# A change to a kernel

A Trainium2 kernel in raw Bass. Each change is traced through the code before it is run; then its result is given, and at the end why.

## The inputs

From the reference program:

~~~python
kernel_name = 'mk_conv_attn_hybrid_d2_conv_nchw256_r4_ddac19'
~~~

The reference program's inputs, by name, type and shape:

~~~text
x: float32 [4, 64, 56, 56]
L0_conv_w1c: float32 [32, 64]
L0_conv_b1c: float32 [32]
L0_conv_w2c: float32 [32, 64]
L0_conv_b2c: float32 [32]
L0_conv_w3c: float32 [64, 64]
L0_conv_b3c: float32 [64]
L0_conv_bn1_g: float32 [32]
L0_conv_bn1_b: float32 [32]
L0_conv_bn1_m: float32 [32]
L0_conv_bn1_v: float32 [32]
L0_conv_cw1: float32 [32, 32]
L0_conv_bn2_g: float32 [32]
L0_conv_bn2_b: float32 [32]
L0_conv_bn2_m: float32 [32]
L0_conv_bn2_v: float32 [32]
L0_conv_cw2: float32 [8, 32]
L0_conv_cw2_b: float32 [8]
L1_attn_att_w: float32 [192]
L1_attn_z_w: float32 [64, 128]
L1_attn_z_b: float32 [64]
L1_attn_r_w: float32 [64, 128]
L1_attn_r_b: float32 [64]
L1_attn_f_w: float32 [64, 128]
L1_attn_f_b: float32 [64]
L1_ffn_Wg: float32 [64, 8]
L1_ffn_bg: float32 [8]
L1_ffn_W1: float32 [8, 64, 256]
L1_ffn_b1: float32 [8, 256]
L1_ffn_W2: float32 [8, 256, 64]
L1_ffn_b2: float32 [8, 64]
~~~

## The kernel

This version passes the check below. Parts that the changes do not touch are left out, as marked.

~~~python
from contextlib import ExitStack
import numpy as np
import concourse.bass as bass
from concourse import mybir
F32 = mybir.dt.float32
F16 = mybir.dt.float16
ALU = mybir.AluOpType
ACT = mybir.ActivationFunctionType
AX = mybir.AxisListType
B, C, H, W = 4, 64, 56, 56
PIX = H * W
PAIRS = B // 2
K, PAD = 7, 3
HP, WP = H + 2 * PAD, W + 2 * PAD
CR = 32
NH, SP = 8, 8
NQ = 4
ROWS = 8
CH = ROWS * W
NCH = H // ROWS
STEPS = 2 * K
# ... lines 22 to 25 left out
BANK = 512
EPS = 1e-5
def taps(j):
    return j // 2, NQ * (j % 2), NQ if j % 2 == 0 else K - NQ
# ... lines 30 to 35 left out
CONV_COLS, CONV_N = columns([
    ("w1", PAIRS * 128), ("w2", PAIRS * 128), ("w3", 2 * PAIRS * 128), ("cw1", 128), ("cw2", 32),
    ("pair_mean", 128), ("tap_in", 32), ("rot1", 128), ("rot2", 128), ("tap_sum_all", 128),
# ... lines 39 to 42 left out
def conv_prepare(nc, x, consts, tok_c, cst, tok, x1, x2p, x3st, x3_dram, x3_sent):
    with ExitStack() as ctx:
        def sb(name, shape, dt=F32):
            return ctx.enter_context(nc.sbuf_tensor(name, shape, dt))
        def sem(name):
            return ctx.enter_context(nc.semaphore(name))
# ... lines 49 to 57 left out
        half = sb("cp_half", [128, 2])
# ... lines 59 to 80 left out
        def mat(name, i=0, n=128):
            a = CONV_COLS[name][0] + i * n
            return cst[:, a:a + n]
        with nc.Block() as block:
# ... lines 85 to 98 left out
            def _(pool):
                pool.wait_ge(var_ready, 1)
                pool.tensor_tensor(bnv[:, :], bnv[:, :], half[:, :], ALU.pow).then_inc(rstd_ready, 1)
                pool.wait_ge(var_ready, 2)
                pool.tensor_tensor(rstd[:, :], var[:, :], half[:, :], ALU.pow).then_inc(rstd_ready, 1)
            @block.vector
            def _(v):
# ... lines 106 to 111 left out
                v.tensor_copy(half[:, 0:1], vec("mhalf"))
                v.tensor_copy(half[:, 1:2], vec("mhalf"))
# ... lines 114 to 116 left out
                link(v.tensor_tensor(tmp[:, 0:1], vec("g1"), bnv[:, 0:1], ALU.mult))
                link(v.tensor_tensor(tmp[:, 1:2], vec("g2"), bnv[:, 1:2], ALU.mult))
                link(v.tensor_tensor(tmp[:, 2:3], vec("b1"), vec("m1"), ALU.subtract))
                link(v.scalar_tensor_tensor(out=tmp[:, 2:3], in0=tmp[:, 2:3], scalar=tmp[:, 0:1],
                                            in1=vec("t1"), op0=ALU.mult, op1=ALU.add))
                link(v.tensor_tensor(tmp[:, 3:4], vec("b2"), tmp[:, 0:1], ALU.mult))
                link(v.tensor_tensor(vec("m2"), vec("m2"), tmp[:, 1:2], ALU.mult))
                link(v.tensor_tensor(vec("t2"), vec("t2"), vec("m2"), ALU.subtract))
                v.tensor_scalar(cwt[:, :], mat("cw1"), tmp[:, 1:2], None, ALU.mult).then_inc(bn_ready, 1)
                v.wait_ge(cw_turned, 1)
                v.tensor_copy(mat("cw1"), psx[:, 1, 0, 0:128]).then_inc(cw_copied, 1)
# ... lines 128 to 134 left out
                link(v.tensor_tensor(mom[:, :, 0], mv[:, :, 0], mv[:, :, 0], ALU.mult))
# ... lines 136 to 139 left out
                link(v.tensor_tensor(var[:, :], gm[:, :, 0], gm[:, :, 0], ALU.mult))
# ... lines 141 to 143 left out
                for t in range(PAIRS):
                    v.tensor_scalar(xn[:, t, :], xin[:, t, :], gm[:, t, 0:1], rstd[:, t:t + 1],
                                    ALU.subtract, ALU.mult).then_inc(xn_ready, 1)
# ... lines 147 to 161 left out
            def _(act):
# ... lines 163 to 165 left out
                for k in range(NCH):
# ... lines 167 to 171 left out
                    act.activation(x2v[:, rows, PAD:PAD + W], ps[:, 1, :].rearrange("p (r c) -> p r c", c=W),
                                   ACT.Identity, bias=tmp[:, 3:4], scale=tmp[:, 0:1]).then_inc(evac_done, 1)
                    for s in range(2):
                        x3v = x3st[:, s, 0:PADDED].rearrange("p (r c) -> p r c", c=WP)
                        act.activation(x3v[:, rows, PAD:PAD + W],
                                       ps[:, 2 + s, :].rearrange("p (r c) -> p r c", c=W), ACT.Identity,
                                       bias=vec("b3b" if s else "b3a")).then_inc(evac_done, 1)
            @block.tensor
            def _(pe):
                pe.wait_ge(c_in, 16)
                pe.wait_ge(bn_ready, 1)
                pe.transpose(psx[:, 1, 0, 0:128], cwt[:, :], mat("ident")).then_inc(cw_turned, 1)
                pe.wait_ge(moments, 1)
                pe.matmul(psx[:, 0, 0, 0:4], mat("pair_mean"), mom[:, :, :].rearrange("p t m -> p (t m)"),
                          start=True, stop=True).then_inc(grouped, 1)
                for k in range(NCH):
# ... lines 188 to 191 left out
                    for o, name, i in ((0, "w1", 0), (1, "w2", 0), (2, "w3", 0), (3, "w3", PAIRS)):
                        for t in range(PAIRS):
# ... lines 194 to 196 left out
                            ins = pe.matmul(psx[part, k % 2, o, 0:CH], mat(name, i + t)[:, part],
                                            xn[:, t, k * CH:(k + 1) * CH], start=True, stop=True,
                                            tile_position=(0, 64 * t))
                    ins.then_inc(conv_done, 1)
def conv_main(nc, x, cst, front, win, x3_dram, x3_sent, conv_out, tres_in, last_in, early_added):
    with ExitStack() as ctx:
# ... lines 203 to 206 left out
        def sem(name):
            return ctx.enter_context(nc.semaphore(name))
        QCH = CH // NQ
        EXT = QCH // 2
        ND, RING = 3, 18
        diff = sb("cm_diff", [128, ND, NQ, CH])
        hid = sb("cm_hid", [128, 2, B, CH])
        lg = sb("cm_lg", [128, RING, CH])
        prod = sb("cm_prod", [128, 2, NQ, CH + EXT])
        top = sb("cm_top", [128, 2, CH])
        topb = sb("cm_topb", [128, CH])
        rden_q = sb("cm_rden_q", [128, 2, EXT])
        rden_d = sb("cm_rden_d", [128, NQ, QCH])
        rden = sb("cm_rden", [128, CH])
        cout = sb("cm_cout", [128, 2, CH])
        ps_hid = psum("cm_ps_hid", [128, B, BANK])
        ps_lg = psum("cm_ps_lg", [128, BANK])
        ps_acc = psum("cm_ps_acc", [128, 2, BANK])
        ps_ev = psum("cm_ps_ev", [128, BANK])
        sub_done = sem("cm_sub_done")
        relu_done = sem("cm_relu_done")
        hid_done = sem("cm_hid_done")
# ... lines 229 to 235 left out
        ev_done = sem("cm_ev_done")
        ext_done = sem("cm_ext_done")
        win_in = [sem(f"cm_win_in{a}") for a in range(2)]
        prod_done = sem("cm_prod_done")
        acc_done = sem("cm_acc_done")
        acc_out = sem("cm_acc_out")
        rden_done = sem("cm_rden_done")
        rden_placed = sem("cm_rden_placed")
        wide_done = sem("cm_wide_done")
        wide_out = sem("cm_wide_out")
        out_done = sem("cm_out_done")
        out_sent = sem("cm_out_sent")
# ... lines 248 to 259 stand in the diff
        def vec(name):
            a = CONV_COLS["vec"][0] + VEC[name]
            return cst[:, a:a + 1]
        def step_at(T, d):
# ... lines 264 to 291 stand in the diff
            return win[:, c % 2, 4 * hs:4 * hs + 4, dy * WP:(dy + ROWS) * WP] \
                .rearrange("p s (r c) -> p s r c", c=WP)[:, :, :, x0:x0 + W]
        def lane_bias(s):
            return vec("cw2b" if taps(s % STEPS)[2] == NQ else "cw2b3")
        tres, xa = tokens_of_front(front), second_window(win)
        with nc.Block() as block:
            @block.sync
            def _(sp):
# ... lines 300 to 303 left out
                for i in range(NCH + 2):
                    if i < NCH:
                        if i >= 2:
                            sp.wait_ge(prod_done, (i - 1) * 2 * STEPS)
                        for b in range(B):
                            src = bass.AP(tensor=x3_dram.tensor, offset=b * NH * SP * STAGE + i * (ROWS * WP),
                                          ap=[[1, NQ], [SP * STAGE, NH], [STAGE, SP], [1, WIN]])
                            sp.dma_start(win[32 * b:32 * b + 32, i % 2, :, :], src).then_inc(win_in[i % 2], 16)
                    if i >= 2:
                        c = i - 2
                        sp.wait_ge(out_done, c + 1)
                        for r in range(4):
                            dst = bass.AP(tensor=conv_out.tensor, offset=r * PIX + c * CH,
                                          ap=[[C * PIX, B], [SP * PIX, NH], [4 * PIX, 2], [1, CH]])
                            sp.dma_start(dst, cout[32 * r:32 * r + 32, :, :]).then_inc(out_sent, 16)
                        sp.wait_ge(out_sent, (c + 1) * 64)
                    if i == NCH:
                        sp.wait_ge(sub_done, N)
                        sp.wait_ge(hid_done, N)
                        sp.wait_ge(prod_done, (NCH - 1) * 2 * STEPS)
# ... lines 324 to 330 left out
            def _(pool):
                def sub(s):
                    c, k = divmod(s, STEPS)
                    dy, x0, n = taps(k)
                    if s >= ND:
                        pool.wait_ge(hid_done, s - ND + 1)
                    a = bass.AP(tensor=front, offset=c * CH, ap=[[PIX + PADDED, 128], [0, n], [1, CH]])
                    b = bass.AP(tensor=front, offset=c * (ROWS * WP) + PIX + dy * WP + x0,
                                ap=[[PIX + PADDED, 128], [1, n], [WP, ROWS], [1, W]])
                    pool.tensor_tensor(diff[:, s % ND, 0:n, :].rearrange("p n (r c) -> p n r c", c=W),
                                       a.rearrange("p n (r c) -> p n r c", c=W), b, ALU.subtract).then_inc(sub_done, 1)
                def shift(s):
                    c, k = divmod(s, STEPS)
                    if k == 0:
                        pool.wait_ge(top_done, 2 * c + 2)
# ... lines 346 to 367 stand in the diff
                    pool.tensor_tensor(tres[:, t, early], tres[:, t, early], xa[:, t, early],
                                       ALU.add).then_inc(early_added, 1)
            @block.vector
            def _(v):
                def running(s):
                    c, k = divmod(s, STEPS)
                    v.wait_ge(logit_out, s + 1)
# ... lines 375 to 383 left out
                def across(c, turn):
                    v.wait_ge(rot_done, 2 * c + turn + 1)
                    if turn == 1 and c >= 1:
                        v.wait_ge(shift_done, c * STEPS)
                    v.tensor_tensor(topb[:, :] if turn else top[:, c % 2, :], ps_lg[:, 0:CH], top[:, c % 2, :],
                                    ALU.max).then_inc(top_done, 1)
                def product(s, hs):
                    c, k = divmod(s, STEPS)
                    if by_pool(s, hs):
                        return
# ... lines 394 to 402 stand in the diff
                v.memset(rden_d[:, :, :], 0.0).then_inc(lanes_done, 1)
                for T in TURNS:
                    c = chunk_at(T, MUL_D)
                    if c is not None:
                        v.wait_ge(wide_out, c + 1)
                        v.tensor_tensor(cout[:, :, :], cout[:, :, :],
                                        rden[:, :].unsqueeze(1).broadcast_to([128, 2, CH]),
                                        ALU.mult).then_inc(out_done, 1)
                    c = chunk_at(T, WIDE_D)
                    if c is not None:
                        v.wait_ge(acc_out, c + 1)
                        v.reciprocal(rden_q[:, :, :], rden_q[:, :, :]).then_inc(rden_done, 1)
                    if step_at(T, 2) is not None:
                        running(T - 2)
                    if step_at(T, SUM_D) is not None:
                        product(T - SUM_D, 0)
                    for turn, d in ((1, SECOND_TURN), (0, FIRST_TURN)):
# ... lines 420 to 427 stand in the diff
                    n = taps(s % STEPS)[2]
                    act.wait_ge(sub_done, s + 1)
                    act.activation(diff[:, s % ND, 0:n, :], diff[:, s % ND, 0:n, :], ACT.Relu).then_inc(relu_done, 1)
                def hidden(s):
                    n = 32 * taps(s % STEPS)[2]
                    act.wait_ge(hid_done, s + 1)
                    if s >= 2:
                        act.wait_ge(logit_done, s - 1)
                    act.activation(hid[0:n, s % 2, :, :], ps_hid[0:n, :, 0:CH], ACT.Relu,
                                   bias=vec("t2")[0:n]).then_inc(hrelu_done, 1)
                def logits(s):
                    act.wait_ge(logit_done, s + 1)
                    act.activation(lg[:, s % RING, :], ps_lg[:, 0:CH], ACT.Identity,
                                   bias=lane_bias(s)).then_inc(logit_out, 1)
# ... lines 442 to 459 stand in the diff
                        act.wait_ge(out_sent, c * 64)
                    act.copy(rden_q[:, :, :], ps_acc[:, :, CH:CH + EXT])
                    act.copy(cout[:, :, :], ps_acc[:, :, 0:CH]).then_inc(acc_out, 1)
                def place(c):
                    act.wait_ge(rden_done, c + 1)
                    if c == 0:
                        act.wait_ge(lanes_done, 2)
                    else:
                        act.wait_ge(wide_done, c)
                    for q in range(NQ):
                        part = slice(32 * q, 32 * q + 32)
                        ins = act.copy(rden_d[part, q, :], rden_q[part, :, :].rearrange("p h n -> p (h n)"))
                    ins.then_inc(rden_placed, 1)
                def widened(c):
                    act.wait_ge(wide_done, c + 1)
                    if c >= 1:
# ... lines 476 to 489 stand in the diff
                    if c is not None:
                        widened(c)
                    c = chunk_at(T, OUT_D)
                    if c is not None:
# ... lines 494 to 499 stand in the diff
                    n = taps(s % STEPS)[2]
                    if s >= 1:
                        pe.wait_ge(hrelu_done, s)
                    pe.wait_ge(relu_done, s + 1)
                    for q in range(n):
                        for b in range(B):
                            rows = slice(32 * b, 32 * b + 32)
                            ins = pe.matmul(ps_hid[32 * q:32 * q + 32, b, 0:CH], mat("cw1")[rows, 32 * b:32 * b + 32],
                                            diff[rows, s % ND, q, :], start=True, stop=True,
                                            tile_position=(32 * b, 32 * q))
                    ins.then_inc(hid_done, 1)
                def logits(s):
                    c, k = divmod(s, STEPS)
# ... lines 513 to 519 left out
                    for b in range(B):
                        ins = pe.matmul(ps_lg[32 * b:32 * b + 32, 0:CH], mat("cw2", 32), hid[:, s % 2, b, :],
                                        start=True, stop=True, tile_position=(0, 32 * b))
                    ins.then_inc(logit_done, 1)
                def rotate(c, turn):
                    pe.wait_ge(run_done, min(N, (c + 1) * STEPS + turn))
                    if turn == 1:
                        pe.wait_ge(top_done, 2 * c + 1)
                    pe.matmul(ps_lg[:, 0:CH], mat("rot1" if turn else "rot2"), top[:, c % 2, :], start=True,
                              stop=True).then_inc(rot_done, 1)
                def widen(c, T):
                    pe.wait_ge(run_done, min(N, T - 1))
                    pe.wait_ge(rden_placed, c + 1)
                    pe.matmul(ps_lg[:, 0:CH], mat("tap_sum_all"), rden_d[:, :, :].rearrange("p q n -> p (q n)"),
                              start=True, stop=True).then_inc(wide_done, 1)
# ... lines 535 to 557 stand in the diff
                        if c is not None:
                            rotate(c, turn)
                    c = chunk_at(T, WIDE_D)
                    if c is not None:
# ... lines 562 to 569 stand in the diff
GROUP = 4
NG = -(-NT // GROUP)
E, HID = 8, 256
HT = E * HID // 128
EP = E // 2
BACK = 13
TOK_COLS, TOK_N = columns([
# ... lines 577 to 591 left out
def attention(nc, tok, tres, xa, xhat, xT, xs, vh, vl, wa, attn, early_added, last_in, t1_dram, in_t, rden_dram):
    with ExitStack() as ctx:
# ... lines 594 to 597 left out
        def sem(name):
            return ctx.enter_context(nc.semaphore(name))
        QT = 4
        HALF_KEYS = (NT - 1) // 2 * TT
        KEYS = HALF_KEYS // 4
        PARTS = 8
# ... lines 604 to 619 left out
        rden = sb("at_rden", [128, CH])
# ... lines 621 to 677 left out
        def mat(name, i=0, n=128):
            a = TOK_COLS[name][0] + i * n
            return tok[:, a:a + n]
# ... lines 681 to 685 left out
        def prob_of(s):
            return prob_last[:, :].unsqueeze(1) if s == SL - 1 else prob[:, s % NP, :, :]
        def steps(eng, body):
            assert NCH % 2 == 1
            for b in range(B):
                body(b, 0, b * NCH, b % 2)
                body(b, 1, b * NCH + 1, (b + 1) % 2)
                with eng.Fori(0, (NCH - 3) // 2) as pair:
# ... lines 694 to 704 left out
        def rough_range(b, q):
            if b == B:
                return range(0)
            first = QT * PARTS
            per = (MAXIMA - first) // (NCH - 1)
            return range(first + per * (q - 1) if q else 0, first + per * q)
        def top_tiles(q):
            first = -(-q * CH // TT)
            return range(first, min(NT, -(-(q + 1) * CH // TT)))
# ... lines 714 to 735 left out
        def group_columns(g):
            tiles = group_tiles(g)
            return slice(tiles[0] * TT, tiles[0] * TT + sum(tile_tokens(n) for n in tiles))
        def first_bank(k):
            return ps_s[:, k % 4 // 2, k % 2, 0:CH]
        with nc.Block() as block:
            @block.sync
            def _(sp):
# ... lines 744 to 747 left out
                def stack(t):
# ... lines 749 to 759 left out
                    for i in range(2):
                        b = 2 * t + i
                        for half in range(2):
                            keys = slice(half * HALF_KEYS, (half + 1) * HALF_KEYS)
                            sp.dma_start(xs[64 * half:64 * half + C - 1, b, 0:HALF_KEYS],
                                         hi[t][64 * i:64 * i + C - 1, keys]).then_inc(spread[b], 16)
                            sp.dma_start(xs[64 * half:64 * half + 64, b, HALF_KEYS:2 * HALF_KEYS],
# ... lines 767 to 778 left out
                def denominators(m, k, n):
                    sp.wait_ge(sums_out, n + 1)
                    for a in range(2):
                        sp.dma_start(halves[:, a, :],
                                     stage[64 * a + C - 1:64 * a + C, n % 2, :]
                                     .rearrange("p (a n) -> p a n", n=DN)).then_inc(gathered, 16)
                    sp.dma_start(moved_half[sum_rows(m), n % 2, :],
                                 stage[sum_rows(m + 1), n % 2, :]).then_inc(half_in, 16)
                    sp.wait_ge(inverted, n + 1)
                    sp.dma_start(rden_dram.rearrange("o (a n) -> (o a) n", n=DN), den[:, :]).then_inc(rden_sent, 16)
                    sp.wait_ge(rden_sent, (n + 1) * 16)
                    if n > 0:
                        sp.wait_ge(divided, n + 2)
                    sp.dma_start(rden[:, :], rden_dram.broadcast_to([128, CH])).then_inc(rden_in, 16)
                stack(0)
                for i in range(B * NCH):
                    if i >= 2:
                        denominators(*divmod(i - 2, NCH), i - 2)
# ... lines 797 to 802 left out
                for i in range(B * NCH - 2, B * NCH):
                    denominators(*divmod(i, NCH), i)
# ... lines 805 to 807 left out
            def _(pool):
# ... lines 809 to 818 left out
                def finish(m, k, n, par):
# ... lines 820 to 826 left out
                    pool.tensor_tensor(at, at, rden[sum_rows(m), :], ALU.mult).then_inc(divided, 1)
# ... lines 828 to 832 left out
            def _(pe):
                def turn(t, g):
# ... lines 835 to 840 left out
                    for n in group_tiles(g):
                        w = tile_tokens(n)
                        ins = pe.matmul(turn_bank(t, g)[0:w, (n % GROUP) * 128:(n % GROUP) * 128 + 128],
                                        tres[:, t, n * TT:n * TT + w], mat("centre"), start=True, stop=True)
                    ins.then_inc(turned, 1)
                def turn_back(t, g):
# ... lines 847 to 849 left out
                    elif g >= 2:
                        pe.wait_ge(back_out, t * NG + g - 1)
                    for n in group_tiles(g):
                        w = tile_tokens(n)
                        ins = pe.transpose(back_bank(t, g)[:, (n % GROUP) * TT:(n % GROUP) * TT + w],
                                           xT[0:w, t, n, :], mat("ident")[0:w, 0:w])
                    ins.then_inc(back, 1)
                def project(b, k, bank):
                    image = slice(64 * (b % 2), 64 * (b % 2) + 64)
                    for copy in range(2):
                        ins = pe.matmul(bank[64 * copy:64 * copy + 64, :], proj[image, :], xhat[image, b // 2, columns_of(k)],
                                        start=True, stop=True, tile_position=(64 * (b % 2), 64 * copy))
                    ins.then_inc(v_done, 1)
                def rough_scores(b, q, i, j):
                    e = rough_range(b, q)[j]
                    a, part = divmod(e, PARTS)
                    kb, half = divmod(part, 2)
                    if j >= RB:
                        pe.wait_ge(rough_max, b * MAXIMA + e - RB + 1)
                    elif j == TURN_BANK and i > 0:
                        pe.wait_ge(top_half, i)
                    elif j == PROJECT_BANK and i > 0 and before(b, q, 1)[0] < B - 1:
                        pe.wait_ge(vl_done, i + NCH)
                    w = query_rows(a)
                    rows = slice(64 * half, 64 * half + 64)
                    queries = vh[rows, b, a * TT:a * TT + w]
                    ins = pe.matmul(ps_m[0:w, j % RB, 0:KEYS], queries, xs[rows, b, kb * KEYS:(kb + 1) * KEYS],
                                    start=True, stop=True, tile_position=(64 * half, 0))
                    if part == PARTS - 2:
                        ins = pe.matmul(ps_m[0:w, j % RB, KEYS:KEYS + LAST], queries, xs[rows, b, 2 * HALF_KEYS:PIX],
                                        start=True, stop=True, tile_position=(64 * half, 0))
                    ins.then_inc(rough_done, 1)
                def scores(m, k, n, par, s, part):
# ... lines 883 to 885 left out
                    if s == SL - 1:
                        half = vl if part else vh
                        ins = pe.matmul(bank[0:LAST, 0, :], xs[:, m, 2 * HALF_KEYS:PIX], half[:, m, columns_of(k)],
                                        start=(part == 0), stop=(part == 1))
                    else:
                        for h, half in enumerate((vh, vl)):
                            for a in range(2):
                                rows = slice(64 * a, 64 * a + 64)
                                at = part * HALF_KEYS + s * TT
                                ins = pe.matmul(bank[:, a, :], xs[rows, m, at:at + TT], half[rows, m, columns_of(k)],
                                                start=(part + h == 0), stop=(part + h == 2), tile_position=(64 * a, 0))
                    if part == 1:
                        ins.then_inc(score_done, 1)
                def sums(m, n, s, a):
                    if a == 0:
                        if s == 0 and isinstance(n, int) and n == 0:
                            pe.wait_ge(prob_zero, 1)
                        elif s == 0:
                            pe.wait_ge(sums_out, n)
                        pe.wait_ge(exp_done, n * SL + s + 1)
                    t = tiles(s)[a]
                    i = m % 2
                    ins = pe.matmul(ps_a[64 * a:64 * a + 64, 0:CH], xT[:, m // 2, t, 64 * i:64 * i + 64],
                                    prob_of(s)[:, a, :], start=(s == 0), stop=(s + a == SL - 1), tile_position=(0, 64 * a))
                    if a == len(tiles(s)) - 1:
                        ins.then_inc(sum_done, 1)
                pe.matmul(ps_s[:, 0, 0, 0:3 * C], mat("drop"), mat("wa", 0, 3 * C), start=True, stop=True)
                pe.matmul(ps_s[:, 0, 1, 0:1], mat("drop"), vec("wb"), start=True, stop=True).then_inc(folded, 1)
# ... lines 914 to 926 left out
                def body(b, q, i, par):
# ... lines 928 to 938 left out
                    for s in range(SL):
                        if attend and s >= LAG + 1 and (s % 2 == 1 or s == SL - 1):
                            for back in range(s - LAG - s % 2, s - LAG + 1):
                                for a in range(len(tiles(back))):
                                    sums(m, i - 1, back, a)
# ... lines 944 to 961 left out
                        if b < B and s == turn_at(q):
                            count = len(top_tiles(q))
                            pe.wait_ge(top_done, i + 1)
                            pe.transpose(ps_m[0:count, TURN_BANK, 0:TT], mtop[:, 0:count],
                                         mat("ident")).then_inc(top_turned, 1)
# ... lines 967 to 974 left out
            def _(act):
# ... lines 976 to 979 left out
                def body(b, q, i, par):
# ... lines 981 to 983 left out
                    for s in range(SL):
                        if step != (0, 0):
# ... lines 986 to 995 left out
                            act.activation(prob_of(s)[0:w, 0:a, :], ps_s[0:w, (s + 1 - par) % 2, 0:a, 0:CH],
                                           ACT.Exp).then_inc(exp_done, 1)
# ... lines 998 to 1037 left out
            def _(v):
# ... lines 1039 to 1063 left out
                def normalize(t, g):
                    at = by_row(xT[:, t, :, :], g)
                    v.wait_ge(rstd_done, t * NG + g + 1)
                    v.tensor_tensor(at, at, rstd[0:group_rows(g), t, rows(g)].unsqueeze(2).broadcast_to(list(at.shape)),
                                    ALU.mult).then_inc(normed, 1)
# ... lines 1069 to 1074 left out
                def second_half(t):
                    v.wait_ge(hi_done, NG + t)
                    v.scalar_tensor_tensor(out=lo[t], in0=xhat[:, t, :], scalar=vec("keep"), in1=hi[t],
                                           op0=ALU.mult, op1=ALU.subtract).then_inc(split, 1)
# ... lines 1079 to 1109 left out
                def invert(n):
# ... lines 1111 to 1113 left out
                    v.reciprocal(den[:, :], den[:, :]).then_inc(inverted, 1)
                def body(b, q, i, par):
# ... lines 1116 to 1137 left out
                    if b < B:
# ... lines 1139 to 1145 left out
                        v.tensor_scalar(mrow[0:count, :], ps_m[0:count, TURN_BANK, 0:TT], -1.0, None,
                                        ALU.mult).then_inc(top_half, 1)
# ... lines 1148 to 1150 left out
                last = B * NCH - 1
                block_out(last, last % 2)
                invert(last)
def gates_and_experts(nc, tok, ffn_c, wa, xhat, xT, attn, tres, in_t, t1_dram, out):
    with ExitStack() as ctx:
        def sb(name, shape, dt=F32):
            return ctx.enter_context(nc.sbuf_tensor(name, shape, dt))
        def sem(name):
            return ctx.enter_context(nc.semaphore(name))
        R = NT * 2
# ... lines 1161 to 1177 left out
        lg = sb("ge_lg", [128, R, E])
# ... lines 1179 to 1256 left out
        def mat(name, i=0, n=128):
            cols, tile = (FFN_COLS, ffn) if name in FFN_COLS else (TOK_COLS, tok)
            a = cols[name][0] + i * n
            return tile[:, a:a + n]
# ... lines 1261 to 1284 left out
        with nc.Block() as block:
# ... lines 1286 to 1309 left out
            def _(pe):
                def gate_input(n):
# ... lines 1312 to 1318 left out
                    for i in range(2):
                        part = slice(64 * i, 64 * i + 64)
                        ins = pe.matmul(gate_bank(n)[part, 0:CH], mat("wx", 2 * j + i, C)[part, :],
                                        xhat[part, t, columns_of(k)], start=True, stop=False,
                                        tile_position=(64 * i, 64 * i))
                    ins.then_inc(input_done, 1)
                def gate_sums(n):
                    (t, k), j = divmod(n // 3, NCH), n % 3
                    pe.wait_ge(input_done, n + 1)
                    for i in range(2):
                        part = slice(64 * i, 64 * i + 64)
                        other = slice(64 - 64 * i, 128 - 64 * i)
                        ins = pe.matmul(gate_bank(n)[part, 0:CH], wa[other, j * C:(j + 1) * C],
                                        attn[other, 2 * t + 1, columns_of(k)], start=False, stop=True,
                                        tile_position=(64 - 64 * i, 64 * i))
# ... lines 1334 to 1468 left out
                def fold(b, u):
                    i = b % 2
                    pe.wait_ge(sum_done, u * 3 + 3)
                    pe.matmul(ps_t[64 * i:64 * i + 64, 0:CH], mat("fold", 0, C), total[:, 1, :], start=True,
                              stop=True, tile_position=(0, 64 * i)).then_inc(total_done, 1)
# ... lines 1474 to 1482 left out
            def _(act):
# ... lines 1484 to 1519 left out
                for i in range(FRONT):
# ... lines 1521 to 1527 left out
                    if i == 4:
                        act.wait_ge(ffn_in, 16)
                        act.copy(w1h[:, :], mat("w1", 0, E * HID)).then_inc(cast, 1)
                    if i == 5:
                        act.copy(spread16[:, :], mat("spread", 0, 2 * EP * 128)).then_inc(cast, 1)
# ... lines 1533 to 1551 left out
                def body(b, k, u, before):
                    for j in range(HT):
# ... lines 1554 to 1557 left out
                        act.activation(hid[:, j % NHB, :], hidden_bank(j)[:, 0:CH], ACT.Gelu,
                                       bias=mat("b1", n, 1)).then_inc(gelu_done, 1)
# ... lines 1560 to 1564 left out
            def _(v):
# ... lines 1566 to 1570 left out
                def residual_of_gates(t, k):
# ... lines 1572 to 1579 left out
                    v.scalar_tensor_tensor(out=tres[:, t, at], in0=r, scalar=0.5, in1=tres[:, t, at],
                                           op0=ALU.mult, op1=ALU.add).then_inc(used, 1)
# ... lines 1582 to 1591 left out
                def normalize(t, g):
                    at = by_row(xT[:, t, :, :], g)
                    v.wait_ge(rstd_done, t * NG + g + 1)
                    v.tensor_tensor(at, at, rstd[0:group_rows(g), rows_of(g)].unsqueeze(2).broadcast_to(list(at.shape)),
                                    ALU.mult).then_inc(normed, 1)
# ... lines 1597 to 1626 left out
                def weights(t):
# ... lines 1628 to 1632 left out
                    v.tensor_tensor(lg[:, :, :], one1[:, :, :], eq[:, :, :], ALU.add).then_inc(w_done, 1)
# ... lines 1634 to 1641 left out
                for i in range(FRONT):
# ... lines 1643 to 1650 left out
                    if i == BACK_D + 1:
                        v.wait_ge(cast, 1)
                        v.tensor_tensor(w1l[:, :], mat("w1", 0, E * HID), w1h[:, :], ALU.subtract).then_inc(w1l_done, 1)
# ... lines 1654 to 1698 left out
                def body(b, k, u, before):
                    for ep in range(EP):
# ... lines 1701 to 1710 left out
                        v.scalar_tensor_tensor(out=part[:, ep, :], in0=out_bank(b, k, ep)[:, 0:CH], scalar=mat("b2", ep, 1),
                                               in1=wide[:, :], op0=ALU.add,
                                               op1=ALU.mult).then_inc(part_done, 1)
# ... lines 1714 to 1816 left out
def build(nc, x, conv_c, tok_c, ffn_c, out):
# ... lines 1818 to 1821 left out
    with ExitStack() as whole:
# ... lines 1823 to 1844 left out
        with nc.sbuf_tensor("attn", [128, B, PIX], F32) as attn:
            with nc.sbuf_tensor("vh", [128, B, PIX], F16) as vh, nc.sbuf_tensor("vl", [128, B, PIX], F16) as vl:
# ... lines 1847 to 1911 left out
~~~

## The check

Each version is built for the chip and then run in the instruction-level simulator with its race detector on. The run must end, and the outputs must be finite and agree with the reference within bounds. A version can fail by a data race, a semaphore race, a deadlock, NaN or inf, wrong values, a read of memory that it has not written, or a refusal by the build. The simulator fills memory that was never written with NaN and refuses most reads of bytes that still belong to an earlier tile. The race detector takes semaphore waits and drains, with what follows from them, as order. Queue order serves between TensorE's matmuls and transposes, except in the row-tile case below; on another engine it does not order a compute instruction's write after an earlier compute instruction's read, whatever the distance. It also counts as data races, when nothing orders them, two engines on one PSUM bank and 32-partition quadrant, reads included; two matmuls from different row tiles of one tiling mode into one bank and quadrant; and two Pool instructions in which different Q7 cores both read or both write the same 16 partitions, the cores being counted from each operand's start partition. A wait on an engine's compute instruction covers its earlier compute instructions. Most reads of SBUF or PSUM bytes last written under another tensor's name are refused, padding included.

## Change 1, to the kernel above

~~~diff
--- before.py
+++ after.py
@@ -248,12 +248,15 @@
         lanes_done = sem("cm_lanes_done")
         flat_ev_done = sem("cm_flat_ev_done")
         pool_prod_done = sem("cm_pool_prod_done")
+        den_done = sem("cm_den_done")
+        last_rden_done = sem("cm_last_rden_done")
         N = NCH * STEPS
         SHIFT_D, SUM_D = 17, 18
         LAST = STEPS - 1
         FIRST_TURN, SECOND_TURN = LAST + 2, LAST + 3
         OUT_D, WIDE_D, MUL_D = LAST + SUM_D + 1, LAST + SUM_D + 2, LAST + SUM_D + 3
-        TURNS = range(-1, N - STEPS + MUL_D + 1)
+        POOL_LATE, AHEAD = 2, 2
+        TURNS = range(-1, N + SUM_D + POOL_LATE + 1)
         def mat(name, n=128):
             a = CONV_COLS[name][0]
             return cst[:, a:a + n]
@@ -264,28 +267,30 @@
             return T - d if 0 <= T - d < N else None
         def chunk_at(T, d):
             c, k = divmod(T - d, STEPS)
-            return c if k == 0 and 0 <= c < NCH else None
+            return c if k == 0 and 0 <= c < (NCH - 1 if d in (OUT_D, WIDE_D, MUL_D) else NCH) else None
         D0 = N - STEPS
-        SHIFTS_AHEAD = 6
-        spare = diff[:, :, :, :].rearrange("p d q n -> p (d q n)")[:, 0:2 * NQ * (CH + EXT)] \
+        spare = diff[:, :, :, :].rearrange("p d q n -> p (d q n)")[:, 0:2 * NQ * CH] \
             .rearrange("p (h q n) -> p h q n", h=2, q=NQ)
         def by_pool(s, hs):
-            return s >= D0 and (2 * (s - D0) + hs) % 3 == 1
-        def pool_halves(s, hs):
-            return sum(by_pool(t, h) for t in range(D0, N) for h in range(2) if (t, h) <= (s, hs))
-        def vector_halves(s, hs):
-            return 2 * s + hs + 1 - pool_halves(s, hs)
-        def halves_of(s):
-            return spare if s >= D0 and (s - D0) % 2 == 0 else prod
+            return s >= D0 and (s - D0) % 2 == 0 and hs == 1
+        def drain_turn(s, hs):
+            return s + SUM_D + hs + (POOL_LATE if by_pool(s, hs) else 0)
+        last_halves = sorted(((s, hs) for s in range(D0, N) for hs in range(2)),
+                             key=lambda half: (drain_turn(*half), by_pool(*half), -half[1]))
+        pool_halves = [half for half in last_halves if by_pool(*half)]
+        vector_halves = [half for half in last_halves if not by_pool(*half)]
+        def summed(half):
+            return 2 * D0 + last_halves.index(half) + 1
         def wide_ev(s):
             return ps_hid[:, s % B, 0:CH] if s >= D0 else ps_ev[:, 0:CH]
-        def halves_free(eng, s, hs):
-            if s == D0:
-                eng.wait_ge(hid_done, N)
-            elif s > D0:
-                eng.wait_ge(acc_done, 2 * (s - 2) + hs + 1)
-            elif s >= 1:
-                eng.wait_ge(acc_done, 2 * (s - 1) + hs + 1)
+        def product_of(s, hs):
+            if s < D0:
+                return prod[:, hs, :, 0:CH]
+            if by_pool(s, hs):
+                return spare[:, pool_halves.index((s, hs)) % 2, :, :]
+            return prod[:, vector_halves.index((s, hs)) % 2, :, 0:CH]
+        def products_ready(s, hs):
+            return 2 * D0 + vector_halves.index((s, hs)) + 1 if s >= D0 else 2 * s + hs + 1
         def window_of(s, hs):
             c, k = divmod(s, STEPS)
             dy, x0, _ = taps(k)
@@ -346,22 +351,25 @@
                     pool.tensor_tensor(lg[:, s % RING, :], lg[:, s % RING, :], topb[:, :],
                                        ALU.subtract).then_inc(shift_done, 1)
                 def product(s, hs):
-                    c = s // STEPS
+                    c, n = s // STEPS, pool_halves.index((s, hs))
                     pool.wait_ge(win_in[c % 2], 64 * (c // 2 + 1))
-                    pool.wait_ge(flat_ev_done, pool_halves(s, hs))
-                    halves_free(pool, s, hs)
+                    pool.wait_ge(flat_ev_done, s - D0 + 1)
+                    if n >= 2:
+                        pool.wait_ge(acc_done, summed(pool_halves[n - 2]))
+                    else:
+                        pool.wait_ge(hid_done, N)
                     ev = lg[:, s % RING, :].unsqueeze(1).broadcast_to([128, 4, CH])
-                    pool.tensor_tensor(halves_of(s)[:, hs, :, 0:CH].rearrange("p s (r c) -> p s r c", c=W),
+                    pool.tensor_tensor(product_of(s, hs).rearrange("p s (r c) -> p s r c", c=W),
                                        ev.rearrange("p s (r c) -> p s r c", c=W), window_of(s, hs),
                                        ALU.mult).then_inc(pool_prod_done, 1)
-                for T in range(-1, N + SHIFT_D + SHIFTS_AHEAD):
+                ahead = 6
+                for T in range(-1, N + SHIFT_D + ahead):
                     if step_at(T, -1) is not None:
                         sub(T + 1)
                     if step_at(T, SHIFT_D) is not None:
                         shift(T - SHIFT_D)
-                    for hs in range(2):
-                        if by_pool(T - SHIFT_D - SHIFTS_AHEAD, hs):
-                            product(T - SHIFT_D - SHIFTS_AHEAD, hs)
+                    if by_pool(T - SHIFT_D - ahead, 1):
+                        product(T - SHIFT_D - ahead, 1)
                 early = slice(0, PIX - CH)
                 for t in range(PAIRS):
                     pool.wait_ge(tres_in[t], 32)
@@ -394,9 +402,15 @@
                     if k == 0 and hs == 0:
                         v.wait_ge(win_in[c % 2], 64 * (c // 2 + 1))
                     v.wait_ge(ev_done, s + 1)
-                    halves_free(v, s, hs)
+                    n = vector_halves.index((s, hs)) if s >= D0 else None
+                    if s >= D0 and n >= 2:
+                        v.wait_ge(acc_done, summed(vector_halves[n - 2]))
+                    elif s >= D0:
+                        v.wait_ge(acc_done, 2 * (D0 - 1) + n + 1)
+                    elif s >= 1:
+                        v.wait_ge(acc_done, 2 * (s - 1) + hs + 1)
                     ev = wide_ev(s).unsqueeze(1).broadcast_to([128, 4, CH])
-                    v.tensor_tensor(halves_of(s)[:, hs, :, 0:CH].rearrange("p s (r c) -> p s r c", c=W),
+                    v.tensor_tensor(product_of(s, hs).rearrange("p s (r c) -> p s r c", c=W),
                                     ev.rearrange("p s (r c) -> p s r c", c=W), window_of(s, hs),
                                     ALU.mult).then_inc(prod_done, 1)
                 v.memset(hid[96:128, 1, :, :], 0.0).then_inc(lanes_done, 1)
@@ -420,8 +434,17 @@
                         c = chunk_at(T, d)
                         if c is not None:
                             across(c, turn)
+                    if T == N - 1 + SUM_D:
+                        v.wait_ge(den_done, STEPS)
+                        v.wait_ge(out_done, NCH - 1)
+                        v.reciprocal(rden[:, :], ps_ev[:, 0:CH]).then_inc(last_rden_done, 1)
                     if step_at(T, SUM_D) is not None:
                         product(T - SUM_D, 1)
+                v.wait_ge(acc_done, 2 * N)
+                v.wait_ge(out_sent, (NCH - 1) * 64)
+                v.wait_ge(last_rden_done, 1)
+                v.tensor_tensor(cout[:, :, :], ps_acc[:, :, 0:CH], rden[:, :].unsqueeze(1).broadcast_to([128, 2, CH]),
+                                ALU.mult).then_inc(out_done, 1)
             @block.scalar
             def _(act):
                 def front_relu(s):
@@ -442,18 +465,19 @@
                 def exp_wide(s):
                     act.wait_ge(shift_done, s + 1)
                     if s >= D0 + B:
-                        act.wait_ge(prod_done, vector_halves(s - B, 1))
+                        act.wait_ge(prod_done, products_ready(s - B, 1 if (s - D0) % 2 else 0))
                     elif 1 <= s < D0:
                         act.wait_ge(prod_done, 2 * s)
                     act.activation(wide_ev(s), lg[:, s % RING, :], ACT.Exp).then_inc(ev_done, 1)
+                def exp_flat(s):
+                    act.wait_ge(ev_done, s + 1)
+                    act.activation(lg[:, s % RING, :], lg[:, s % RING, :], ACT.Exp).then_inc(flat_ev_done, 1)
                 def exp_ext(s):
-                    halves_free(act, s, 1)
-                    act.activation(halves_of(s)[:, :, :, CH:CH + EXT],
+                    if s >= 1:
+                        act.wait_ge(acc_done, 2 * s)
+                    act.activation(prod[:, :, :, CH:CH + EXT],
                                    lg[:, s % RING, :].rearrange("p (r h n) -> p h r n", h=2, n=EXT),
                                    ACT.Exp).then_inc(ext_done, 1)
-                    if by_pool(s, 0) or by_pool(s, 1):
-                        act.wait_ge(ext_done, s + 1)
-                        act.activation(lg[:, s % RING, :], lg[:, s % RING, :], ACT.Exp).then_inc(flat_ev_done, 1)
                 def sums_out(c):
                     act.wait_ge(acc_done, (c + 1) * 2 * STEPS)
                     if c >= 1:
@@ -476,14 +500,14 @@
                         act.wait_ge(out_done, c)
                     act.copy(rden[:, :], ps_lg[:, 0:CH]).then_inc(wide_out, 1)
                 for T in TURNS:
-                    if step_at(T, SUM_D) is not None:
+                    if step_at(T, SUM_D) is not None and T - SUM_D < D0:
                         exp_wide(T - SUM_D)
                     if step_at(T, -1) is not None:
                         front_relu(T + 1)
                     c = chunk_at(T, WIDE_D)
                     if c is not None:
                         place(c)
-                    if step_at(T, SUM_D) is not None:
+                    if step_at(T, SUM_D) is not None and T - SUM_D < D0:
                         exp_ext(T - SUM_D)
                     if step_at(T, 0) is not None:
                         hidden(T)
@@ -494,6 +518,9 @@
                         sums_out(c)
                     if step_at(T, 1) is not None:
                         logits(T - 1)
+                    if step_at(T, SUM_D - AHEAD) is not None and T - SUM_D + AHEAD >= D0:
+                        exp_wide(T - SUM_D + AHEAD)
+                        exp_flat(T - SUM_D + AHEAD)
             @block.tensor
             def _(pe):
                 def hidden(s):
@@ -535,23 +562,35 @@
                     pe.wait_ge(wide_out, c + 1)
                 def sums(s, hs):
                     c, k = divmod(s, STEPS)
-                    if hs == 0:
-                        if k == 0 and c >= 1:
-                            pe.wait_ge(acc_out, c)
+                    if k == 0 and hs == 0 and c >= 1:
+                        pe.wait_ge(acc_out, c)
+                    if by_pool(s, hs):
+                        pe.wait_ge(pool_prod_done, pool_halves.index((s, hs)) + 1)
+                    else:
+                        pe.wait_ge(prod_done, products_ready(s, hs))
+                    if s < D0:
                         pe.wait_ge(ext_done, s + 1)
-                    if by_pool(s, hs):
-                        pe.wait_ge(pool_prod_done, pool_halves(s, hs))
+                        first, last = k == 0, k == STEPS - 1
                     else:
-                        pe.wait_ge(prod_done, vector_halves(s, hs))
+                        same = [half for half in last_halves if half[1] == hs]
+                        first, last = (s, hs) == same[0], (s, hs) == same[-1]
                     for r in range(4):
-                        ins = pe.matmul(ps_acc[32 * r:32 * r + 32, hs, 0:CH + EXT], mat("tap_in", 32),
-                                        halves_of(s)[:, hs, r, :], start=(k == 0), stop=(k == STEPS - 1),
-                                        tile_position=(0, 32 * r))
+                        moving, n = (prod[:, hs, r, :], CH + EXT) if s < D0 else (product_of(s, hs)[:, r, :], CH)
+                        ins = pe.matmul(ps_acc[32 * r:32 * r + 32, hs, 0:n], mat("tap_in", 32), moving,
+                                        start=first, stop=last, tile_position=(0, 32 * r))
                     ins.then_inc(acc_done, 1)
+                def denominators(s):
+                    if s == D0:
+                        pe.wait_ge(prod_done, 2 * D0)
+                    pe.wait_ge(flat_ev_done, s - D0 + 1)
+                    for r in range(4):
+                        ins = pe.matmul(ps_ev[32 * r:32 * r + 32, 0:CH], mat("tap_in", 32), lg[:, s % RING, :],
+                                        start=(s == D0), stop=(s == N - 1), tile_position=(0, 32 * r))
+                    ins.then_inc(den_done, 1)
                 for T in TURNS:
                     if step_at(T, 0) is not None:
                         hidden(T)
-                    if step_at(T, SUM_D + 1) is not None:
+                    if step_at(T, SUM_D + 1) is not None and T - SUM_D - 1 < D0:
                         sums(T - SUM_D - 1, 1)
                     for turn, d in ((1, SECOND_TURN), (0, FIRST_TURN)):
                         c = chunk_at(T, d)
@@ -562,8 +601,13 @@
                         widen(c, T)
                     if step_at(T, 1) is not None:
                         logits(T - 1)
-                    if step_at(T, SUM_D) is not None:
+                    if step_at(T, SUM_D) is not None and T - SUM_D < D0:
                         sums(T - SUM_D, 0)
+                    for s, hs in last_halves:
+                        if drain_turn(s, hs) == T:
+                            sums(s, hs)
+                    if step_at(T, SUM_D) is not None and T - SUM_D >= D0:
+                        denominators(T - SUM_D)
 TT = 128
 NT = -(-PIX // TT)
 LAST = PIX - (NT - 1) * TT
~~~

### Trace

1. The diff, hunk by hunk.
 - Semaphores `den_done` and `last_rden_done` are added. `TURNS` gets a new end, and `POOL_LATE, AHEAD = 2, 2` appears.
 - Index helpers: `chunk_at` drops the last chunk for OUT/WIDE/MUL. `spare`, `by_pool`, `drain_turn`, `last_halves`, `product_of` and `products_ready` cover the last chunk's products in `diff` and `prod`.
 - Pool: `product` takes only hs = 1 of even last-chunk steps, with waits on `flat_ev_done`, `acc_done` and `hid_done`.
 - Vector: `product` has new reuse waits. A reciprocal of `ps_ev` and a final multiply from `ps_acc` are added.
 - Scalar: `exp_flat` is split out and `exp_ext` stops at D0. For s >= D0, `exp_wide` and `exp_flat` move to the end of turn s + SUM_D - AHEAD.
 - Tensor: `sums` follows `last_halves`, and `denominators` accumulates into `ps_ev`.

2. Constants. STEPS = 14, NCH = 7, N = 98, D0 = 84, SUM_D = 18, FIRST_TURN = 15, SECOND_TURN = 16, OUT_D = 32, WIDE_D = 33, MUL_D = 34. `TURNS` is -1..118. The largest `drain_turn` is (96,1): 96 + 18 + 1 + 2 = 117, inside the range.

3. The order of the last halves. Turn 102 has (84,0) and turn 103 has (85,0). Turn 104 has (85,1), (86,0), and turn 105 has (87,0), then pool half (84,1). The end is turn 115 with (97,0), (94,1), turn 116 with (97,1) and turn 117 with (96,1). TensorE issues in list order, so `summed` gives 169 for (84,0), 170 for (85,0), 171 for (85,1), 172 for (86,0), 173 for (87,0) and 174 for (84,1). `sums(83, 1)` is issued in turn 102 ahead of the drain and brings 168. The counts agree.

4. Does Vector's issue order match `vector_halves`? Vector issues (84,0); (85,0), (85,1); (86,0); (87,0), (87,1). The list has the same order, so indices 0..5 match. Slot reuse: n = 0 waits for 167, which is `sums(83,0)` on slot 0. n = 1 waits for 168, and n = 2 waits for 169, the read of (84,0) in slot 0. `v.wait_ge(acc_done, summed(vector_halves[n - 2]))` closes the reuse of `prod`.

5. PSUM groups. For hs = 0 the first is (84,0) and the last (97,0). For hs = 1 the first is (85,1) and the last (96,1). Each matmul writes one quadrant of one `ps_acc` bank, and the start flag falls on the first issued. `pe.wait_ge(acc_out, c)` with c = 6 precedes both, and `sums_out(5)` supplies it in Scalar turn 5*14 + 32 = 102. The grouping itself is sound.

6. May `exp_wide(84)` write `ps_hid` bank 0 in turn 100? Scalar's `hidden(97)` is issued in turn 97 and `logits(97)` in turn 98 with `act.wait_ge(logit_done, s + 1)` = 98. TensorE's `hidden(97)` writes are complete because `act.wait_ge(hid_done, s + 1)` required 98. Scalar's read in `hidden(97)` is ordered if TensorE `logits` waits on `hrelu_done`; that line is left out. Nothing printed shows a fault here.

7. Can `shift_done` reach 85 while Scalar stands in turn 100? `shift(84)` needs `top_done` 14, from Vector `across(6, 1)` in turn 84 + 16 = 100. That needs TensorE `rotate(6, 1)` in turn 100, which needs `run_done` 98. `running(97)` is in Vector turn 99 and uses `logit_out` 98, from Scalar turn 98. Vector reaches `across` after `product(82, 0)`, which needs `ev_done` 83. Scalar issued `exp_wide(82)` at the head of turn 100, so this is met. `exp_wide(84)` can therefore execute.

8. The `ev_done` counts around the seam, by hand. Scalar's loop has two sites:
 - `if step_at(T, SUM_D) is not None and T - SUM_D < D0: exp_wide(T - SUM_D)` at the head of the turn;
 - `if step_at(T, SUM_D - AHEAD) is not None and T - SUM_D + AHEAD >= D0:` with `exp_wide(T - SUM_D + AHEAD)` and `exp_flat(T - SUM_D + AHEAD)` at its end.
 Turn 99: the head issues `exp_wide(81)`, bringing `ev_done` to 82. The end has T - 16 = 83 < 84, so nothing is issued.
 Turn 100: the head issues `exp_wide(82)`, bringing 83. The end has T - 16 = 84, so `exp_wide(84)` is issued and brings 84. Then `exp_flat(84)` is issued.
 Turn 101: the head would issue `exp_wide(83)`.
 The steps leave in the order 82, 84, 83.

9. What does `exp_flat(84)` wait for? `act.wait_ge(ev_done, s + 1)` asks for 85. The increments ahead of it on Scalar are `exp_wide(0)` to `exp_wide(82)`, 83 in number, plus `exp_wide(84)`: 84 in total. The 85th belongs to `exp_wide(83)`, in the same instruction stream after this wait. The only printed increment of `ev_done` is `.then_inc(ev_done, 1)` inside `exp_wide`, which only Scalar issues. The wait cannot be met on any schedule, and Scalar stops in turn 100.

10. Who stops with it? Vector's `product(83, 0)` waits for `ev_done` 84, which the out-of-order `exp_wide(84)` satisfies. It reads `ps_ev` still holding step 82's exponential, a stale value. The conflicting write `exp_wide(83)` never executes, so that pair does not meet. TensorE `sums(83, 0)` waits `ext_done` 84, from `exp_ext(83)` in Scalar turn 101, and stops. Vector then stops at `product(84, 0)` on `ev_done` 85. Pool reaches `product(84, 1)` in its turn 84 + 17 + 6 = 107 and stops on `flat_ev_done` 1.

11. Is anything else met earlier? Before turn 100, `exp_ext` waits `acc_done` 2*s and Vector `product` waits 2*(s-1)+hs+1, the same values the removed `halves_free` gave for s < D0. `chunk_at` is unchanged for chunks 0..5. Pool's product slots in `spare` wait `hid_done` N and are not reached.

12. Operands of the added instructions. Pool's product uses `lg`, `win` and `diff`, all SBUF. The final multiply reads one tensor from PSUM (`ps_acc`) and one from SBUF (`rden`), inside the one-PSUM-input rule of the Trainium skill's "PSUM — Partial Sum Buffer". The denominator matmul writes 448 fp32 per partition, under one bank. `spare` takes 2*4*448 = 3584 of the 3*4*448 = 5376 elements in `diff`. No refusal shows.

13. Ranking. The unreachable `ev_done` 85 at `exp_flat(84)` holds on every schedule and stalls all the engines that depend on Scalar. The stale `ps_ev` read is real, but its result reaches no output before the halt. The forecast is a deadlock in Scalar's turn 100, caused by `AHEAD` = 2 placing step 84 before step 83.

Verdict before the run: it deadlocks (chance of passing: 3 in 100).

### Result

The version deadlocked.

~~~text
DeadlockException: Deadlock detected!
simulate(): machine quiescent with 22 timeline(s) still parked — deadlock:
  Core 0: ACT waits for an instruction of its own.
  The program has branches, so an instruction said to be still to come may never run.
  Core 0: ACT is stuck at I-2805 (Activation, kernel.py:474): cm_ev_done (Sem136) is 84 and must be >= 85. ACT I-2808 (Activation, kernel.py:471) would add 1, but comes 2 instructions after this wait, on the same engine; 13 more instructions would add to it.
  Core 0: DVE is stuck at I-1567 (EventSemaphore, just before kernel.py:413): cm_ev_done (Sem136) is 84 and must be >= 85. ACT I-2808 (Activation, kernel.py:471) would add 1, but comes 2 instructions after I-2805, where ACT is stuck; 13 more instructions would add to it.
  Core 0: PL is stuck at I-670 (EventSemaphore, just before kernel.py:362): cm_flat_ev_done (Sem150) is 0 and must be >= 1. ACT I-2805 (Activation, kernel.py:474) would add 1, but ACT is stuck at it; 13 more instructions would add to it.
  Core 0: SP is s
~~~

## Trying a fix

Step 9 found this: I-2805 is `exp_flat(84)`, ACT's wait for 85 on `cm_ev_done` at 84, and I-2808 is `exp_wide(83)`. DVE and PL follow; the SP line is cut. A repair must issue step 83 first; `AHEAD` alone sets that distance.

~~~diff
--- before.py
+++ after.py
@@ -256,5 +256,5 @@
         FIRST_TURN, SECOND_TURN = LAST + 2, LAST + 3
         OUT_D, WIDE_D, MUL_D = LAST + SUM_D + 1, LAST + SUM_D + 2, LAST + SUM_D + 3
-        POOL_LATE, AHEAD = 2, 2
+        POOL_LATE, AHEAD = 2, 1
         TURNS = range(-1, N + SUM_D + POOL_LATE + 1)
         def mat(name, n=128):
~~~

With `AHEAD` = 1, the head of Scalar's turn 101 issues `exp_wide(83)` and its end issues `exp_wide(84)`, so `exp_flat(84)` finds 85. Step 97 comes in turn 114, before `denominators(97)` in turn 115. `exp_wide(88)` needs count 169, brought in Vector's turn 102. The drain's waits show no cycle. The remaining risk is a hidden race in the drain, or an order resting on left-out waits in TensorE `logits` or Sync's final loads. Chance of passing: 85 in 100.

The patched version passed the check.

The pass confirms that issuing step 83 before step 84 removes the deadlock and that the drain's waits hold under the race detector; the patched version was not run on a chip. The patch cures the fault. By turn numbers it gives up one of the two turns by which `exp_wide` and `exp_flat` were to run ahead, for all 14 last steps. In Scalar's stream the end of turn `s + 17` stands directly before the head of turn `s + 18`, where `exp_wide` stood before the change, so its lead over that place is gone. The end of turn 100 is another place to mend: `exp_wide(83)` issued there before step 84, untried. That a repair must issue step 83 first was too strict: a semaphore of their own for the last 14 steps would also keep each count to its step.

## Why change 1 failed

An in-order stream cannot pass a wait whose missing increment stands behind it. The rule comes from the code and the message. The Trainium skill's "PSUM — Partial Sum Buffer" calls the ScalarE queue strict FIFO, and "Debugging Trainium Hangs" lists unsatisfiable semaphore waits as a cause of hangs.

Before the change one site issued every `exp_wide`, at the head of its turn, so a count of `s + 1` always named step `s`. A chip would hang too (not run).

The trace in hindsight. The verdict before the run was right: steps 8 and 9 decide the case, and they hold.

Step 1 is wrong that `TURNS` gets a new end: only the expression is new, and both give 119.

Step 11 is too broad where it says "Pool's product slots in `spare` wait `hid_done` N". Of the seven Pool halves only n = 0 and 1, the first use of each slot, have that wait; the other five wait on `acc_done`.

Step 6 rested on a left-out line, the TensorE `logits` wait, and said so. The patched version's pass finds the same write to `ps_hid` ordered one turn later.

The result confirms step 10's stops for Vector and Pool. The stop it gives TensorE is not in the printed part of the message. Its second fault, `product(83, 0)` let through by step 84's increment, is gone from the patched version: there the 84th `ev_done` comes from `exp_wide(83)`.

To carry over. When a change issues some steps of a loop earlier than others but keeps one counting semaphore waited at `s + 1`, list the increments in issue order across the seam and check that the count still names the step, above all where the same engine waits on it.
